# A change to a kernel

A Trainium2 kernel in raw Bass. Each change is traced through the code before it is run; then its result is given, and at the end why.

## The inputs

From the reference program:

~~~python
kernel_name = 'mk_audio_tower_d1_tok_audfeat512_r4_81dd2d'
~~~

The reference program's inputs, by name, type and shape:

~~~text
x: float32 [32, 125, 24]
L0_tok_W: float32 [128, 120]
L0_tok_b: float32 [128]
L0_tok_gamma: float32 [128]
L0_tok_beta: float32 [128]
L0_attn_Wq: float32 [128, 128]
L0_attn_bq: float32 [128]
L0_attn_Wk: float32 [128, 128]
L0_attn_bk: float32 [128]
L0_attn_Wv: float32 [128, 128]
L0_attn_bv: float32 [128]
L0_attn_Wo: float32 [128, 128]
L0_attn_bo: float32 [128]
L0_ffn_gate_w: float32 [16, 128]
L0_ffn_re_w1: float32 [16, 128, 512]
L0_ffn_re_b1: float32 [16, 512]
L0_ffn_re_w2: float32 [16, 512, 128]
L0_ffn_re_b2: float32 [16, 128]
L0_ffn_se_w1: float32 [2, 128, 512]
L0_ffn_se_b1: float32 [2, 512]
L0_ffn_se_w2: float32 [2, 512, 128]
L0_ffn_se_b2: float32 [2, 128]
~~~

## The kernel

This version passes the check below. Parts that the changes do not touch are left out, as marked.

~~~python
from contextlib import ExitStack
import concourse.bass as bass
from concourse import mybir
P = 128
F32 = mybir.dt.float32
ALU = mybir.AluOpType
ACT = mybir.ActivationFunctionType
AX = mybir.AxisListType
COLUMNS = [("tok_b", 1), ("tok_gamma", 1), ("tok_beta", 1), ("bk", 2), ("b1", 72)]
WIDE = [("wk", 256), ("wqv", 256), ("wo", 128), ("gate", 16), ("ident", 128), ("head_of", 16), ("rank", 16)]
ROWS = [("bqv", 256), ("bo", 128), ("ones", 128)]
def spans(groups):
    at, out = 0, {}
    for name, width in groups:
        out[name] = (at, at + width)
        at += width
    return out, at
def count(n, most):
    if isinstance(n, int):
        return None if n <= 0 else min(n, most)
    return n
def build(nc, xT, tok_w, columns, wide, rows, re_w1, re_w2, se_w1, se_w2, re_b2, se_b2, out):
    D, B, T = xT.shape
    CTX = tok_w.shape[0] // D
    S = T - CTX + 1
    C = tok_w.shape[1]
    H, DH = 8, 16
    HP = 2 * DH
    G = H * HP // P
    E, _, F = re_w1.shape
    SH = se_w1.shape[0]
    EX = E + SH
    FB = F // P
    K = 4
    CB = 4
    NCH = B // CB
    CW = CB * S
    BN_EPS = LN_EPS = 1e-5
    ATT_EPS = 1e-6
    col_at, col_n = spans(COLUMNS)
    wide_at, wide_n = spans(WIDE)
    row_at, row_n = spans(ROWS)
    with ExitStack() as ctx:
        def sb(name, shape):
            return ctx.enter_context(nc.sbuf_tensor(name, shape, F32))
        def sem(name):
            return ctx.enter_context(nc.semaphore(name))
        cols_sb = sb("cols_sb", [P, col_n])
        wide_sb = sb("wide_sb", [P, wide_n])
        rows_sb = sb("rows_sb", [1, row_n])
        tokw_sb = sb("tokw_sb", [CTX * D, C])
        w1_sb = sb("w1_sb", [P, EX, F])
        w2_sb = sb("w2_sb", [P, EX, FB, C])
        b2_sb = sb("b2_sb", [EX, C])
        xt_all = sb("xt_all", [P, B, S])
        hid_t = sb("hid_t", [P, B, S])
        y_all = sb("y_all", [S, B, C])
        bn_st = sb("bn_st", [P, NCH, 6])
        bn_mv = sb("bn_mv", [P, 2])
# ... lines 60 to 70 left out
        h2 = sb("h2", [S, 2, C])
        xln = sb("xln", [S, 2, C])
        xlnt = sb("xlnt", [P, 2, S])
        k_t = sb("k_t", [P, 4, G, S])
        q_sb = sb("q_sb", [S, 2, H, DH])
        kden = sb("kden", [S, 2, H])
        krec = sb("krec", [S, 2, H])
        qpad = sb("qpad", [S, 2, H, HP])
        q_t = sb("q_t", [P, 2, G, S])
        v_aug = sb("v_aug", [S, 4, H, DH + 1])
        smax = sb("smax", [S, 2, 2, 4])
        prob = sb("prob", [S, 2, 2, 4, S])
        prob_t = sb("prob_t", [S, 2, 2, 4, S])
        orec = sb("orec", [S, 2, H])
        onorm = sb("onorm", [S, 2, H, DH])
        o_t = sb("o_t", [P, 2, S])
        x2 = sb("x2", [S, 2, C])
        x2t = sb("x2t", [P, 2, S])
        logits = sb("logits", [S, B, E])
        left = sb("left", [S, B, E])
        hit = sb("hit", [S, B, E])
        pick = sb("pick", [S, K, B, E])
        top = sb("top", [S, K, B])
        first = sb("first", [S, B])
        zsum = sb("zsum", [S, B])
        zrec = sb("zrec", [S, B])
        gate_v = sb("gate_v", [S, K, B])
        comb = sb("comb", [S, B, EX])
        comb_b = sb("comb_b", [S, 2, EX])
        comb_t = sb("comb_t", [EX, 2, S])
        act_t = sb("act_t", [P, 2, FB, CW])
        ident = wide_sb[:, wide_at["ident"][0]:wide_at["ident"][1]]
        ident_s = ident[0:S, 0:S]
        wk = wide_sb[:, wide_at["wk"][0]:wide_at["wk"][1]].rearrange("p (g c) -> p g c", g=G)
        wqv = wide_sb[:, wide_at["wqv"][0]:wide_at["wqv"][1]]
        wo = wide_sb[:, wide_at["wo"][0]:wide_at["wo"][1]]
        gate_w = wide_sb[:, wide_at["gate"][0]:wide_at["gate"][1]]
        head_of = wide_sb[:, wide_at["head_of"][0]:wide_at["head_of"][1]].rearrange("p (g h) -> p g h", g=G)
        rank = wide_sb[0:S, wide_at["rank"][0]:wide_at["rank"][1]]
        bqv = rows_sb[0:1, row_at["bqv"][0]:row_at["bqv"][1]]
        bo = rows_sb[0:1, row_at["bo"][0]:row_at["bo"][1]]
        ones = rows_sb[0:1, row_at["ones"][0]:row_at["ones"][0] + S]
        def column(name, n=0):
            at = col_at[name][0] + n
            return cols_sb[:, at:at + 1]
        ps = ctx.enter_context(nc.psum_tensor("ps", [P, 8, 512], F32))
# ... lines 117 to 120 left out
        w_in = sem("w_in")
# ... lines 122 to 171 left out
        x2_sb = sem("x2_sb")
        x2t_psum = sem("x2t_psum")
# ... lines 174 to 182 left out
        cbt_sb = sem("cbt_sb")
        b2_psum = sem("b2_psum")
        b2_added = sem("b2_added")
        f1_psum = sem("f1_psum")
        f1_sb = sem("f1_sb")
        f2_psum = sem("f2_psum")
        f2_added = sem("f2_added")
        def after(eng, s, n, most=B, per=1):
            n = count(n, most)
            if n is not None:
                eng.wait_ge(s, n * per if per != 1 else n)
        def slots(eng, slot):
            lo = 4
            hi = B - 4
            for i in range(-4, lo):
                slot(i, i % 4)
            with eng.Fori(lo, hi - 3, 4) as i:
                for u in range(4):
                    slot(i + u, (lo + u) % 4)
            for i in range(hi, B + 1):
                slot(i, i % 4)
        def lives(b):
            return not isinstance(b, int) or 0 <= b < B
        def pairs(eng, step, lag, lo):
            for i in range(lo):
                step(i, i % 2)
            with eng.Fori(lo, B - 1, 2) as i:
                for u in range(2):
                    step(i + u, u)
            for i in range(B, B + lag):
                step(i, i % 2)
        block = ctx.enter_context(nc.Block())
        @block.sync
        def _(sp):
            for i in range(CTX):
                sp.dma_start(xt_all[i * D:(i + 1) * D, :, :], xT[:, :, i:i + S]).then_inc(frames_in, 16)
            sp.dma_start(wide_sb[:, :], wide).then_inc(params_in, 16)
            sp.dma_start(rows_sb[:, :], rows).then_inc(params_in, 16)
            for e in range(0, E, 4):
                sp.dma_start(w1_sb[:, e:e + 4, :], re_w1[e:e + 4].rearrange("e h f -> h e f")).then_inc(w_in, 16)
                sp.dma_start(w2_sb[:, e:e + 4, :, :].rearrange("p e c h -> p (e c) h"),
                             re_w2[e:e + 4].rearrange("e (c p) h -> p (e c) h", p=P)).then_inc(w_in, 16)
            sp.dma_start(w1_sb[:, E:EX, :], se_w1.rearrange("e h f -> h e f")).then_inc(w_in, 16)
            sp.dma_start(w2_sb[:, E:EX, :, :].rearrange("p e c h -> p (e c) h"),
                         se_w2.rearrange("e (c p) h -> p (e c) h", p=P)).then_inc(w_in, 16)
            sp.dma_start(b2_sb[0:E, :], re_b2).then_inc(w_in, 16)
            sp.dma_start(b2_sb[E:EX, :], se_b2).then_inc(w_in, 16)
            with sp.Fori(0, NCH) as c:
                sp.wait_ge(f2_added, c * (EX * CB) + EX * CB)
                sp.dma_start(out.rearrange("b t c -> t b c")[:, bass.ts(c, CB), :],
                             y_all[:, bass.ts(c, CB), :]).then_inc(stored, 16)
            sp.wait_ge(stored, 16 * NCH)
        W_ALL = 16 * (2 * E // 4 + 4)
        @block.gpsimd
        def _(pool):
            nc.gpsimd.memset(qpad[:, :, :, :], 0.0).then_inc(pads_zero, 1)
            nc.gpsimd.memset(v_aug[:, :, :, :], 1.0).then_inc(pads_zero, 1)
            nc.gpsimd.memset(comb[:, :, :], 1.0 / SH).then_inc(pads_zero, 1)
            def keep_h2(b, p):
                pool.wait_ge(h2_sb, b + 1)
                nc.gpsimd.tensor_copy(y_all[:, b, :], h2[:, p, :]).then_inc(h2_kept, 1)
            pairs(pool, keep_h2, 0, 0)
            def step(b, p):
                pool.wait_ge(x2t_sb, b + 1)
                nc.gpsimd.tensor_copy(xt_all[:, b, :], x2t[:, p, :]).then_inc(x2t_kept, 1)
            pairs(pool, step, 0, 0)
        @block.tensor
        def _(pe):
            pe.wait_ge(frames_in, 16 * CTX)
            pe.wait_ge(tokw_in, 32)
            def tok_chunk(c, p):
                after(pe, tok_sb, c - 1, NCH)
                nc.tensor.matmul(ps[:, p, 0:CW], tokw_sb[:, :], xt_all[0:CTX * D, bass.ts(c, CB), :],
                                 start=True, stop=True).then_inc(tok_psum, 1)
            tok_chunk(0, 0)
            tok_chunk(1, 1)
# ... lines 259 to 262 left out
            def turn_y(b, p):
                pe.wait_ge(yt_sb, b + 1)
                after(pe, st_step, b - 1)
                nc.tensor.transpose(ps[0:S, 2 + p, 0:C], yt[:, p, :], ident).then_inc(y_psum, 1)
            pairs(pe, turn_y, 0, 2)
            def slot(i, r):
                steady = not isinstance(i, int)
                def m0_free(x, o, k, q):
                    for s, n, per in ((x_t_sb, x, 1), (o_t_sb, o, 1), (k_sb, k, G), (q_t_sb, q, 1)):
                        if n is not None:
                            after(pe, s, n, per=per)
                def m1_free(ks, pr, qv, o):
                    for s, n, per in ((ks_read, ks, 1), (h2_sb, pr, 1), (qv_sb, qv, 2), (o_sb, o, 1)):
                        if n is not None:
                            after(pe, s, n, per=per)
# ... lines 278 to 290 left out
                def turn_prob(half):
                    b = i
                    if not lives(b):
                        return
                    pe.wait_ge(s_exp, 2 * b + half + 1)
                    after(pe, p_t_sb, 2 * b - 1 + half, 2 * B)
                    for n in range(4):
                        mm = nc.tensor.transpose(ps[0:S, 4 + half, n * S:(n + 1) * S],
                                                 prob[:, r % 2, half, n, :], ident_s)
                    mm.then_inc(p_t_psum, 1)
# ... lines 301 to 353 left out
                if lives(i):
# ... lines 355 to 357 left out
                    for half in range(2):
                        for n in range(4):
                            h = 4 * (n % 2) + 2 * half + n // 2
                            at = 264 + h * (DH + 1)
                            mm = nc.tensor.matmul(ps[0:S, M1, at:at + DH + 1], prob_t[:, r % 2, half, n, :],
                                                  v_aug[:, r % 4, h, :], start=True, stop=True)
                    mm.then_inc(o_psum, 1)
            slots(pe, slot)
            def gate_step(b, p):
                if lives(b):
                    pe.wait_ge(x2_sb, b + 1)
                    after(pe, x2t_sb, b - 1)
                    nc.tensor.transpose(ps[:, p, 0:S], x2[:, p, :], ident_s).then_inc(x2t_psum, 1)
                if lives(b - 1):
                    pe.wait_ge(x2t_sb, b)
                    after(pe, lg_sb, b - 2)
                    nc.tensor.matmul(ps[0:S, 3 - p, 0:E], x2t[:, 1 - p, :], gate_w,
                                     start=True, stop=True).then_inc(lg_psum, 1)
            pairs(pe, gate_step, 1, 4)
            pe.wait_ge(w_in, W_ALL)
            def bias_step(b, p):
                if lives(b):
                    pe.wait_ge(cb_sb, b + 1)
                    after(pe, cbt_sb, b - 1)
                    nc.tensor.transpose(ps[0:EX, 4 + p, 0:S], comb_b[:, p, :], ident_s).then_inc(cbt_psum, 1)
                if lives(b - 1):
                    pe.wait_ge(cbt_sb, b)
                    after(pe, b2_added, b - 2)
                    nc.tensor.matmul(ps[0:S, 7 - p, 0:C], comb_t[:, 1 - p, :], b2_sb[:, :],
                                     start=True, stop=True).then_inc(b2_psum, 1)
            pairs(pe, bias_step, 1, 4)
            pe.wait_ge(x2t_kept, B)
            pe.wait_ge(b2_added, B)
            def up(c, e, n):
                for fb in range(FB):
                    if fb == 0:
                        pass
                    v = count(n * FB + fb + 1 - FB, 10 ** 6)
                    if v is not None:
                        pe.wait_ge(f1_sb, v)
                    nc.tensor.matmul(ps[:, fb, 0:CW], w1_sb[:, e, fb * P:(fb + 1) * P],
                                     xt_all[:, bass.ts(c, CB), :], start=True, stop=True).then_inc(f1_psum, 1)
            def down(n, e):
                pe.wait_ge(f1_sb, n * FB + FB)
                v = count((n - 1) * CB, 10 ** 6)
                if v is not None:
                    pe.wait_ge(f2_added, v)
                for s in range(CB):
                    for fb in range(FB):
                        mm = nc.tensor.matmul(ps[0:S, 4 + e % 2, s * C:(s + 1) * C],
                                              act_t[:, e % 2, fb, s * S:(s + 1) * S], w2_sb[:, e, fb, :],
                                              start=(fb == 0), stop=(fb == FB - 1))
                    mm.then_inc(f2_psum, 1)
            def chunk(c):
                up(c, 0, c * EX)
                for e in range(EX):
                    if e + 1 < EX:
                        up(c, e + 1, c * EX + e + 1)
                    down(c * EX + e, e)
            chunk(0)
            with pe.Fori(1, NCH) as c:
                chunk(c)
        @block.scalar
        def _(act):
            act.dma_start(tokw_sb[:, :], tok_w).then_inc(tokw_in, 16)
            act.dma_start(cols_sb[:, :], columns).then_inc(tokw_in, 16)
            act.wait_ge(tokw_in, 32)
            with act.Fori(0, NCH - 1, 2) as c0:
                for u in range(2):
                    c = c0 + u
                    act.wait_ge(tok_psum, c + 1)
                    nc.scalar.activation(hid_t[:, bass.ts(c, CB), :].rearrange("p b s -> p (b s)"), ps[:, u, 0:CW],
                                         ACT.Relu, bias=column("tok_b")).then_inc(tok_sb, 1)
            act.wait_ge(bn_var, 1)
            nc.scalar.activation(bn_t[:, 1:2], bn_t[:, 0:1], ACT.Sqrt).then_inc(bn_std, 1)
            def keep_y(b, p):
                act.wait_ge(y_psum, b + 1)
                nc.scalar.copy(y_all[:, b, :], ps[0:S, 2 + p, 0:C]).then_inc(y_sb, 1)
            pairs(act, keep_y, 0, 0)
            act.wait_ge(var1, 1)
            nc.scalar.activation(std1[:, :], rstd1[:, :], ACT.Sqrt).then_inc(std1_ok, 1)
            act.wait_ge(params_in, 32)
            def slot(i, r):
                def exp(half):
                    b = i + 1
                    if lives(b):
                        act.wait_ge(s_sub, 2 * b + half + 1)
                        x = prob[:, (r + 1) % 2, half, :, :]
                        nc.scalar.activation(x, x, ACT.Exp).then_inc(s_exp, 1)
                def keep_prob_t(half):
                    b = i
                    if lives(b):
                        act.wait_ge(p_t_psum, 2 * b + half + 1)
                        after(act, o_psum, b - 1)
                        nc.scalar.copy(prob_t[:, r % 2, half, :, :].rearrange("s n t -> s (n t)"),
                                       ps[0:S, 4 + half, 0:4 * S]).then_inc(p_t_sb, 1)
                if lives(i + 3):
                    b = i + 3
                    act.wait_ge(x_t_psum, b + 1)
                    after(act, qv_psum, b - 1)
                    nc.scalar.copy(xlnt[:, (r + 3) % 2, :], ps[:, M0, 0:S]).then_inc(x_t_sb, 1)
                if lives(i - 1):
                    b = i - 1
                    act.wait_ge(o_t_psum, b + 1)
                    after(act, pr_psum, b - 1)
                    nc.scalar.copy(o_t[:, (r + 3) % 2, :], ps[:, M0, 0:S]).then_inc(o_t_sb, 1)
                exp(0)
                keep_prob_t(0)
                if lives(i + 3):
                    b = i + 3
                    act.wait_ge(k_psum, b + 1)
                    after(act, s_psum, 2 * b - 6, 2 * B)
                    for g in range(G):
                        nc.scalar.activation(k_t[:, (r + 3) % 4, g, :], ps[:, M0, g * S:(g + 1) * S], ACT.Relu,
                                             bias=column("bk", g)).then_inc(k_sb, 1)
                exp(1)
                keep_prob_t(1)
                if lives(i + 2):
                    b = i + 2
                    act.wait_ge(q_t_psum, b + 1)
                    after(act, s_psum, 2 * b - 2, 2 * B)
                    nc.scalar.copy(q_t[:, r % 2, :, :].rearrange("p g s -> p (g s)"),
                                   ps[:, M0, 0:G * S]).then_inc(q_t_sb, 1)
# ... lines 481 to 483 left out
            def keep_x2t(b, p):
                act.wait_ge(x2t_psum, b + 1)
                after(act, lg_psum, b - 1)
                after(act, x2t_kept, b - 1)
                nc.scalar.copy(x2t[:, p, :], ps[:, p, 0:S]).then_inc(x2t_sb, 1)
            pairs(act, keep_x2t, 0, 2)
            act.wait_ge(g_diff, 2)
            nc.scalar.activation(left[:, :, :], left[:, :, :], ACT.Exp).then_inc(g_exp, 1)
            nc.scalar.activation(gate_v[:, :, :], gate_v[:, :, :], ACT.Exp).then_inc(g_exp, 1)
            act.wait_ge(g_diff, 3)
            nc.scalar.activation(gate_v[:, :, :], gate_v[:, :, :], ACT.Exp).then_inc(g_exp, 1)
            def keep_comb_t(b, p):
                act.wait_ge(cbt_psum, b + 1)
                after(act, b2_psum, b - 1)
                nc.scalar.copy(comb_t[:, p, :], ps[0:EX, 4 + p, 0:S]).then_inc(cbt_sb, 1)
            pairs(act, keep_comb_t, 0, 2)
            def chunk(c):
                for e in range(EX):
                    n = c * EX + e
                    v = count((n - 1) * CB, 10 ** 6)
                    if v is not None:
                        act.wait_ge(f2_psum, v)
                    for fb in range(FB):
                        act.wait_ge(f1_psum, n * FB + fb + 1)
                        nc.scalar.activation(act_t[:, e % 2, fb, :], ps[:, fb, 0:CW], ACT.Gelu,
                                             bias=column("b1", e * FB + fb)).then_inc(f1_sb, 1)
            chunk(0)
            with act.Fori(1, NCH) as c:
                chunk(c)
        @block.vector
        def _(dve):
            v = nc.vector
            dve.wait_ge(tokw_in, 32)
            for c in range(NCH):
                dve.wait_ge(tok_sb, c + 1)
                v.bn_stats(bn_st[:, c, :], hid_t[:, c * CB:(c + 1) * CB, :].rearrange("p b s -> p (b s)"))\
                 .then_inc(tok_stats, 1)
            dve.wait_ge(tok_stats, NCH)
            v.bn_aggr(bn_mv[:, :], bn_st[:, :, :]).then_inc(bn_step, 1)
            dve.wait_ge(bn_step, 1)
            v.tensor_scalar(bn_t[:, 0:1], bn_mv[:, 1:2], BN_EPS, None, ALU.add).then_inc(bn_var, 1)
            dve.wait_ge(bn_std, 1)
            v.reciprocal(bn_t[:, 2:3], bn_t[:, 1:2]).then_inc(bn_step, 1)
            dve.wait_ge(bn_step, 2)
            v.tensor_tensor(bn_t[:, 2:3], bn_t[:, 2:3], column("tok_gamma"), ALU.mult).then_inc(bn_step, 1)
            dve.wait_ge(bn_step, 3)
            v.scalar_tensor_tensor(bn_t[:, 3:4], bn_mv[:, 0:1], bn_t[:, 2:3], column("tok_beta"),
                                   ALU.mult, ALU.subtract).then_inc(bn_step, 1)
# ... lines 532 to 564 left out
            def slot(i, r):
# ... lines 566 to 616 left out
                if lives(i):
# ... lines 618 to 623 left out
                    v.tensor_tensor(onorm[:, r % 2, :, :], o[:, :, 0:DH],
                                    orec[:, r % 2, :].unsqueeze(2).broadcast_to([S, H, DH]),
                                    ALU.mult).then_inc(o_sb, 1)
            slots(dve, slot)
            dve.wait_ge(h2_mv, B)
# ... lines 629 to 633 left out
            def gate_step(b, p):
                if lives(b):
                    after(dve, x2t_psum, b - 1)
                    v.tensor_scalar(x2[:, p, :], y_all[:, b, :], mean2[:, bass.ds(b, 1)], rstd2[:, bass.ds(b, 1)],
                                    ALU.subtract, ALU.mult).then_inc(x2_sb, 1)
                if lives(b - 2):
                    dve.wait_ge(lg_psum, b - 1)
                    v.tensor_copy(logits[:, b - 2, :], ps[0:S, 2 + p, 0:E]).then_inc(lg_sb, 1)
            pairs(dve, gate_step, 2, 4)
            dve.wait_ge(lg_sb, B)
            steps = [0]
            def then(ins):
                steps[0] += 1
                ins.then_inc(gstep, 1)
                dve.wait_ge(gstep, steps[0])
            wide3 = [S, B, E]
            then(v.tensor_copy(left[:, :, :], logits[:, :, :]))
            for k in range(K):
                then(v.tensor_reduce(top[:, k, :], left[:, :, :], AX.X, ALU.max))
                then(v.tensor_tensor(hit[:, :, :], left[:, :, :], top[:, k, :].unsqueeze(2).broadcast_to(wide3),
# ... lines 654 to 657 left out
                                     ALU.is_equal))
                then(v.scalar_tensor_tensor(left[:, :, :], pick[:, k, :, :], -3.0e38, left[:, :, :],
                                            ALU.mult, ALU.add))
            v.tensor_tensor(left[:, :, :], logits[:, :, :], top[:, 0, :].unsqueeze(2).broadcast_to(wide3),
                            ALU.subtract).then_inc(g_diff, 1)
            v.tensor_tensor(gate_v[:, :, :], top[:, :, :], top[:, 0, :].unsqueeze(1).broadcast_to([S, K, B]),
                            ALU.subtract).then_inc(g_diff, 1)
            dve.wait_ge(g_exp, 2)
            then(v.tensor_reduce(zsum[:, :], left[:, :, :], AX.X, ALU.add))
# ... lines 667 to 670 left out
            v.tensor_tensor(gate_v[:, :, :], gate_v[:, :, :], first[:, :].unsqueeze(1).broadcast_to([S, K, B]),
                            ALU.subtract).then_inc(g_diff, 1)
            dve.wait_ge(g_exp, 3)
            then(v.tensor_reduce(zsum[:, :], gate_v[:, :, :].rearrange("s k b -> s b k"), AX.X, ALU.add))
# ... lines 675 to 679 left out
                then(v.tensor_tensor(dst, pick[:, k, :, :], gate_v[:, k, :].unsqueeze(2).broadcast_to(wide3), ALU.mult))
                if k:
                    then(v.tensor_tensor(comb[:, :, 0:E], comb[:, :, 0:E], hit[:, :, :], ALU.add))
            def bias_step(b, p):
                if lives(b):
                    after(dve, cbt_psum, b - 1)
                    v.tensor_copy(comb_b[:, p, :], comb[:, b, :]).then_inc(cb_sb, 1)
                if lives(b - 2):
                    d = b - 2
                    dve.wait_ge(b2_psum, d + 1)
                    v.tensor_tensor(y_all[:, d, :], ps[0:S, 6 + p, 0:C], y_all[:, d, :], ALU.add).then_inc(b2_added, 1)
            pairs(dve, bias_step, 2, 4)
            dve.wait_ge(b2_added, B)
            def chunk(c):
                for e in range(EX):
                    n = c * EX + e
                    dve.wait_ge(f2_psum, n * CB + CB)
                    if e:
                        dve.wait_ge(f2_added, n * CB)
                    for s in range(CB):
                        b = c * CB + s
                        v.scalar_tensor_tensor(y_all[:, b, :], ps[0:S, 4 + e % 2, s * C:(s + 1) * C],
                                               comb[:, b, e:e + 1], y_all[:, b, :],
                                               ALU.mult, ALU.add).then_inc(f2_added, 1)
            chunk(0)
            with dve.Fori(1, NCH) as c:
                chunk(c)
def kernel(**inputs):
    import numpy as np
    import concourse.bacc as bacc
    from concourse import mybir as mb
    from concourse.bass_utils import run_bass_kernel_spmd
    a = {k: np.asarray(v) for k, v in inputs.items()}
    H, DH = 8, 16
    C = a["L0_tok_W"].shape[0]
    E, _, F = a["L0_ffn_re_w1"].shape
    B, T, D = a["x"].shape
    f32 = np.float32
    def padded_heads(w):
        o = np.zeros(w.shape[:-1] + (H, 2 * DH), f32)
        o[..., :DH] = w.reshape(w.shape[:-1] + (H, DH))
        return o.reshape(w.shape[:-1] + (2 * H * DH,))
    head_of = np.zeros((2, P, H), f32)
    for h in range(H):
        head_of[h // 4, 32 * (h % 4):32 * (h % 4) + DH, h] = 1.0
    b1 = np.concatenate([a["L0_ffn_re_b1"], a["L0_ffn_se_b1"]]).reshape(-1, P).T
    columns = np.concatenate([a["L0_tok_b"][:, None], a["L0_tok_gamma"][:, None], a["L0_tok_beta"][:, None],
                              padded_heads(a["L0_attn_bk"]).reshape(2, P).T, b1], axis=1)
    wide = np.concatenate([padded_heads(a["L0_attn_Wk"].T), a["L0_attn_Wq"].T, a["L0_attn_Wv"].T, a["L0_attn_Wo"].T,
                           a["L0_ffn_gate_w"].T, np.eye(P, dtype=f32),
                           head_of.transpose(1, 0, 2).reshape(P, 2 * H),
                           np.broadcast_to(np.arange(E, 0, -1, dtype=f32), (P, E))], axis=1)
    rows = np.concatenate([a["L0_attn_bq"], a["L0_attn_bv"], a["L0_attn_bo"], np.ones(P, f32)])[None, :]
    arrays = {"xT": a["x"].transpose(2, 0, 1), "tok_w": a["L0_tok_W"].T, "columns": columns, "wide": wide,
              "rows": rows, "re_w1": a["L0_ffn_re_w1"], "re_w2": a["L0_ffn_re_w2"], "se_w1": a["L0_ffn_se_w1"],
              "se_w2": a["L0_ffn_se_w2"], "re_b2": a["L0_ffn_re_b2"], "se_b2": a["L0_ffn_se_b2"]}
    arrays = {k: np.ascontiguousarray(v) for k, v in arrays.items()}
    nc = bacc.Bacc("TRN2", target_bir_lowering=False, num_devices=1)
    args = [nc.dram_tensor(k, v.shape, mb.dt.from_np(v.dtype), kind="ExternalInput").ap() for k, v in arrays.items()]
    S = T - a["L0_tok_W"].shape[1] // D + 1
    args.append(nc.dram_tensor("y", (B, S, C), mb.dt.float32, kind="ExternalOutput").ap())
    build(nc, *args)
    return run_bass_kernel_spmd(nc, [arrays], core_ids=[0]).results[0]["y"]
~~~

## The check

Each version is built for the chip and then run in the instruction-level simulator with its race detector on. The run must end, and the outputs must be finite and agree with the reference within bounds. A version can fail by a data race, a semaphore race, a deadlock, NaN or inf, wrong values, a read of memory that it has not written, or a refusal by the build. The simulator fills memory that was never written with NaN and refuses most reads of bytes that still belong to an earlier tile.

## Change 1, to the kernel above

~~~diff
--- before.py
+++ after.py
@@ -6,9 +6,10 @@
 ALU = mybir.AluOpType
 ACT = mybir.ActivationFunctionType
 AX = mybir.AxisListType
-COLUMNS = [("tok_b", 1), ("tok_gamma", 1), ("tok_beta", 1), ("bk", 2), ("b1", 72)]
-WIDE = [("wk", 256), ("wqv", 256), ("wo", 128), ("gate", 16), ("ident", 128), ("head_of", 16), ("rank", 16)]
-ROWS = [("bqv", 256), ("bo", 128), ("ones", 128)]
+COLUMNS = [("tok_b", 1), ("tok_gamma", 1), ("tok_beta", 1), ("bk", 2), ("b1", 8)]
+WIDE = [("wk", 256), ("wqv", 256), ("wo", 128), ("gate", 16), ("ident", 128), ("head_of", 16), ("rank", 16),
+        ("before", 128), ("every", 128), ("before_e", 256)]
+ROWS = [("bqv", 256), ("bo", 128), ("ones", 128), ("tile_no", 136)]
 def spans(groups):
     at, out = 0, {}
     for name, width in groups:
@@ -19,7 +20,7 @@
     if isinstance(n, int):
         return None if n <= 0 else min(n, most)
     return n
-def build(nc, xT, tok_w, columns, wide, rows, re_w1, re_w2, se_w1, se_w2, re_b2, se_b2, out):
+def build(nc, xT, tok_w, columns, wide, rows, re_w1, re_w2, se_w1, se_w2, re_b2, se_b2, re_b1, out):
     D, B, T = xT.shape
     CTX = tok_w.shape[0] // D
     S = T - CTX + 1
@@ -35,6 +36,11 @@
     CB = 4
     NCH = B // CB
     CW = CB * S
+    N = B * S
+    TS = P
+    NT = (K * N + E * (TS - 1)) // TS
+    WE = F + FB + FB * C
+    MAGIC = 12582912.0
     BN_EPS = LN_EPS = 1e-5
     ATT_EPS = 1e-6
     col_at, col_n = spans(COLUMNS)
@@ -49,11 +55,14 @@
         wide_sb = sb("wide_sb", [P, wide_n])
         rows_sb = sb("rows_sb", [1, row_n])
         tokw_sb = sb("tokw_sb", [CTX * D, C])
-        w1_sb = sb("w1_sb", [P, EX, F])
-        w2_sb = sb("w2_sb", [P, EX, FB, C])
+        w_all = sb("w_all", [P, E, WE])
+        w1_sb = sb("w1_sb", [P, SH, F])
+        w2_sb = sb("w2_sb", [P, SH, FB, C])
         b2_sb = sb("b2_sb", [EX, C])
         xt_all = sb("xt_all", [P, B, S])
-        hid_t = sb("hid_t", [P, B, S])
+        store = sb("store", [P, B * C])
+        hid_t = store[:, 0:B * S].rearrange("p (b s) -> p b s", b=B)
+        x2_all = store[0:S, :].rearrange("p (b c) -> p b c", b=B)
         y_all = sb("y_all", [S, B, C])
         bn_st = sb("bn_st", [P, NCH, 6])
         bn_mv = sb("bn_mv", [P, 2])
@@ -71,7 +80,12 @@
         h2 = sb("h2", [S, 2, C])
         xln = sb("xln", [S, 2, C])
         xlnt = sb("xlnt", [P, 2, S])
-        k_t = sb("k_t", [P, 4, G, S])
+        w_t = sb("w_t", [P, 4, WE])
+        w_flat = w_t[:, :, :].rearrange("p n w -> p (n w)")
+        prob = w_flat[0:S, 0:16 * S].rearrange("s (p h n t) -> s p h n t", p=2, h=2, n=4)
+        prob_t = w_flat[0:S, 16 * S:32 * S].rearrange("s (p h n t) -> s p h n t", p=2, h=2, n=4)
+        hg_t = sb("hg_t", [P, 4, FB, TS])
+        k_t = hg_t[:, :, :, :].rearrange("p n f t -> p (n f t)")[:, 0:4 * G * S].rearrange("p (n g s) -> p n g s", n=4, g=G)
         q_sb = sb("q_sb", [S, 2, H, DH])
         kden = sb("kden", [S, 2, H])
         krec = sb("krec", [S, 2, H])
@@ -79,17 +93,18 @@
         q_t = sb("q_t", [P, 2, G, S])
         v_aug = sb("v_aug", [S, 4, H, DH + 1])
         smax = sb("smax", [S, 2, 2, 4])
-        prob = sb("prob", [S, 2, 2, 4, S])
-        prob_t = sb("prob_t", [S, 2, 2, 4, S])
         orec = sb("orec", [S, 2, H])
         onorm = sb("onorm", [S, 2, H, DH])
         o_t = sb("o_t", [P, 2, S])
         x2 = sb("x2", [S, 2, C])
         x2t = sb("x2t", [P, 2, S])
-        logits = sb("logits", [S, B, E])
-        left = sb("left", [S, B, E])
-        hit = sb("hit", [S, B, E])
-        pick = sb("pick", [S, K, B, E])
+        BE = B * E
+        pick = w_flat[0:S, 0:K * BE].rearrange("s (k b e) -> s k b e", k=K, b=B)
+        logits, left, hit = (w_flat[0:S, (K + n) * BE:(K + n + 1) * BE].rearrange("s (b e) -> s b e", b=B)
+                             for n in range(3))
+        h_flat = hg_t[:, :, :, :].rearrange("p n f t -> p (n f t)")
+        chosen = h_flat[0:S, 0:BE].rearrange("s (b e) -> s b e", b=B)
+        upto = h_flat[0:S, BE:3 * BE].rearrange("s (n b e) -> s n b e", n=2, b=B)
         top = sb("top", [S, K, B])
         first = sb("first", [S, B])
         zsum = sb("zsum", [S, B])
@@ -99,6 +114,24 @@
         comb_b = sb("comb_b", [S, 2, EX])
         comb_t = sb("comb_t", [EX, 2, S])
         act_t = sb("act_t", [P, 2, FB, CW])
+        zeros = sb("zeros", [P, 4 * C])
+        total = sb("total", [S, E])
+        tiles_of = sb("tiles_of", [S, E])
+        tile_pairs = sb("tile_pairs", [S, E, E])
+        tile_at = sb("tile_at", [S, E])
+        tile_end = sb("tile_end", [S, E])
+        slot_at = sb("slot_at", [S, E])
+        slot_f = sb("slot_f", [S, K, B])
+        slot_u = ctx.enter_context(nc.sbuf_tensor("slot_u", [S, K, B], mybir.dt.uint32))
+        tile_e = sb("tile_e", [1, NT])
+        tile_u = ctx.enter_context(nc.sbuf_tensor("tile_u", [1, NT], mybir.dt.int32))
+        xg = sb("xg", [P, 4, C])
+        xg_t = sb("xg_t", [P, 4, TS])
+        yg = sb("yg", [P, 4, C])
+        back = act_t[0:S, :, :, :].rearrange("s u f w -> s (u f w)")[:, 0:4 * K * C]\
+            .rearrange("s (n k c) -> s n k c", n=4, k=K)
+        slots_x = nc.dram_tensor("slots_x", [NT * TS, C], F32, kind="Internal").ap()
+        slots_y = nc.dram_tensor("slots_y", [NT * TS, C], F32, kind="Internal").ap()
         ident = wide_sb[:, wide_at["ident"][0]:wide_at["ident"][1]]
         ident_s = ident[0:S, 0:S]
         wk = wide_sb[:, wide_at["wk"][0]:wide_at["wk"][1]].rearrange("p (g c) -> p g c", g=G)
@@ -107,6 +140,10 @@
         gate_w = wide_sb[:, wide_at["gate"][0]:wide_at["gate"][1]]
         head_of = wide_sb[:, wide_at["head_of"][0]:wide_at["head_of"][1]].rearrange("p (g h) -> p g h", g=G)
         rank = wide_sb[0:S, wide_at["rank"][0]:wide_at["rank"][1]]
+        before = wide_sb[0:S, wide_at["before"][0]:wide_at["before"][0] + S]
+        every = wide_sb[0:S, wide_at["every"][0]:wide_at["every"][0] + S]
+        before_e = wide_sb[0:S, wide_at["before_e"][0]:wide_at["before_e"][1]].rearrange("p (e f) -> p e f", e=E)
+        tile_no = rows_sb[0:1, row_at["tile_no"][0]:row_at["tile_no"][1]]
         bqv = rows_sb[0:1, row_at["bqv"][0]:row_at["bqv"][1]]
         bo = rows_sb[0:1, row_at["bo"][0]:row_at["bo"][1]]
         ones = rows_sb[0:1, row_at["ones"][0]:row_at["ones"][0] + S]
@@ -183,6 +220,26 @@
         cbt_sb = sem("cbt_sb")
         b2_psum = sem("b2_psum")
         b2_added = sem("b2_added")
+        zero_sb = sem("zero_sb")
+        zero_out = sem("zero_out")
+        x2_kept = sem("x2_kept")
+        chosen_ok = sem("chosen_ok")
+        ranks_psum = sem("ranks_psum")
+        slots_ok = sem("slots_ok")
+        tiles_ok = sem("tiles_ok")
+        scattered = sem("scattered")
+        xg_in = [sem(f"xg_in{n}") for n in range(4)]
+        w_t_sb = sem("w_t_sb")
+        xg_psum = sem("xg_psum")
+        xg_sb = sem("xg_sb")
+        up_psum = sem("up_psum")
+        up_sb = sem("up_sb")
+        down_psum = sem("down_psum")
+        yg_sb = sem("yg_sb")
+        yg_out = [sem(f"yg_out{n}") for n in range(4)]
+        back_in = [sem(f"back_in{n}") for n in range(4)]
+        part = sem("part")
+        y_done = sem("y_done")
         f1_psum = sem("f1_psum")
         f1_sb = sem("f1_sb")
         f2_psum = sem("f2_psum")
@@ -211,6 +268,18 @@
                     step(i + u, u)
             for i in range(B, B + lag):
                 step(i, i % 2)
+        def slots_of_tiles(eng, slot):
+            lo = 4
+            hi = lo + (NT - 2 - lo) // 4 * 4
+            for i in range(-2, lo):
+                slot(i, i % 4)
+            with eng.Fori(lo, hi - 3, 4) as i:
+                for u in range(4):
+                    slot(i + u, u)
+            for i in range(hi, NT):
+                slot(i, i % 4)
+        def has(t):
+            return not isinstance(t, int) or 0 <= t < NT
         block = ctx.enter_context(nc.Block())
         @block.sync
         def _(sp):
@@ -219,25 +288,55 @@
             sp.dma_start(wide_sb[:, :], wide).then_inc(params_in, 16)
             sp.dma_start(rows_sb[:, :], rows).then_inc(params_in, 16)
             for e in range(0, E, 4):
-                sp.dma_start(w1_sb[:, e:e + 4, :], re_w1[e:e + 4].rearrange("e h f -> h e f")).then_inc(w_in, 16)
-                sp.dma_start(w2_sb[:, e:e + 4, :, :].rearrange("p e c h -> p (e c) h"),
-                             re_w2[e:e + 4].rearrange("e (c p) h -> p (e c) h", p=P)).then_inc(w_in, 16)
-            sp.dma_start(w1_sb[:, E:EX, :], se_w1.rearrange("e h f -> h e f")).then_inc(w_in, 16)
-            sp.dma_start(w2_sb[:, E:EX, :, :].rearrange("p e c h -> p (e c) h"),
+                sp.dma_start(w_all[:, e:e + 4, 0:F], re_w1[e:e + 4].rearrange("e h f -> h e f")).then_inc(w_in, 16)
+                for c in range(FB):
+                    sp.dma_start(w_all[:, e:e + 4, F + FB + c * C:F + FB + (c + 1) * C],
+                                 re_w2[e:e + 4, c * P:(c + 1) * P].rearrange("e p h -> p e h")).then_inc(w_in, 16)
+            sp.dma_start(w_all[:, :, F:F + FB], re_b1).then_inc(w_in, 16)
+            sp.dma_start(w1_sb[:, :, :], se_w1.rearrange("e h f -> h e f")).then_inc(w_in, 16)
+            sp.dma_start(w2_sb[:, :, :, :].rearrange("p e c h -> p (e c) h"),
                          se_w2.rearrange("e (c p) h -> p (e c) h", p=P)).then_inc(w_in, 16)
             sp.dma_start(b2_sb[0:E, :], re_b2).then_inc(w_in, 16)
             sp.dma_start(b2_sb[E:EX, :], se_b2).then_inc(w_in, 16)
+            sp.wait_ge(zero_sb, 1)
+            per = NT * TS * C // P
+            sp.dma_start(slots_x.rearrange("(p n) c -> p (n c)", p=P).rearrange("p (r w) -> p r w", w=4 * C),
+                         zeros[:, :].unsqueeze(1).broadcast_to([P, per // (4 * C), 4 * C])).then_inc(zero_out, 16)
+            sp.wait_ge(scattered, 16 * K * B)
+            def load(t, r):
+                after(sp, xg_psum, t - 3, NT)
+                sp.dma_start(xg[:, r, :], slots_x[bass.ts(t, TS), :]).then_inc(xg_in[r], 16)
+            def save(t, r):
+                sp.wait_ge(yg_sb, t + 1)
+                sp.dma_start(slots_y[bass.ts(t, TS), :], yg[:, r, :]).then_inc(yg_out[r], 16)
+            def slot(i, r):
+                if has(i + 4) or i < 0:
+                    if isinstance(i, int) and i == -2:
+                        for t in range(2):
+                            load(t, t)
+                    load(i + 4, r)
+                if has(i):
+                    save(i, r)
+            lo, hi = 4, 4 + (NT - 4 - 4) // 4 * 4
+            for i in range(-2, lo):
+                slot(i, i % 4)
+            with sp.Fori(lo, hi - 3, 4) as i:
+                for u in range(4):
+                    slot(i + u, u)
+            for i in range(hi, NT):
+                slot(i, i % 4)
             with sp.Fori(0, NCH) as c:
-                sp.wait_ge(f2_added, c * (EX * CB) + EX * CB)
+                sp.wait_ge(y_done, c * CB + CB)
                 sp.dma_start(out.rearrange("b t c -> t b c")[:, bass.ts(c, CB), :],
                              y_all[:, bass.ts(c, CB), :]).then_inc(stored, 16)
             sp.wait_ge(stored, 16 * NCH)
-        W_ALL = 16 * (2 * E // 4 + 4)
+        W_ALL = 16 * (E // 4 * (1 + FB) + 1 + 4)
         @block.gpsimd
         def _(pool):
             nc.gpsimd.memset(qpad[:, :, :, :], 0.0).then_inc(pads_zero, 1)
             nc.gpsimd.memset(v_aug[:, :, :, :], 1.0).then_inc(pads_zero, 1)
             nc.gpsimd.memset(comb[:, :, :], 1.0 / SH).then_inc(pads_zero, 1)
+            nc.gpsimd.memset(zeros[:, :], 0.0).then_inc(zero_sb, 1)
             def keep_h2(b, p):
                 pool.wait_ge(h2_sb, b + 1)
                 nc.gpsimd.tensor_copy(y_all[:, b, :], h2[:, p, :]).then_inc(h2_kept, 1)
@@ -245,7 +344,24 @@
             def step(b, p):
                 pool.wait_ge(x2t_sb, b + 1)
                 nc.gpsimd.tensor_copy(xt_all[:, b, :], x2t[:, p, :]).then_inc(x2t_kept, 1)
+                nc.gpsimd.tensor_copy(x2_all[:, b, :], x2[:, p, :]).then_inc(x2_kept, 1)
             pairs(pool, step, 0, 0)
+            pool.wait_ge(x2_kept, B)
+            pool.wait_ge(zero_out, 16)
+            pool.wait_ge(slots_ok, 1)
+            for b in range(B):
+                for k in range(K):
+                    pool.indirect_dma_start(slots_x, bass.IndirectOffsetOnAxis(ap=slot_u[:, k, b:b + 1], axis=0),
+                                            x2_all[:, b, :], None).then_inc(scattered, 16)
+            for r in range(4):
+                pool.wait_ge(yg_out[r], 16 * ((NT - r + 3) // 4))
+            for b in range(B):
+                if b >= 4:
+                    pool.wait_ge(y_done, b - 3)
+                for k in range(K):
+                    pool.indirect_dma_start(back[:, b % 4, k, :], None, slots_y,
+                                            bass.IndirectOffsetOnAxis(ap=slot_u[:, k, b:b + 1], axis=0))\
+                        .then_inc(back_in[b % 4], 16)
         @block.tensor
         def _(pe):
             pe.wait_ge(frames_in, 16 * CTX)
@@ -374,6 +490,10 @@
                     nc.tensor.matmul(ps[0:S, 3 - p, 0:E], x2t[:, 1 - p, :], gate_w,
                                      start=True, stop=True).then_inc(lg_psum, 1)
             pairs(pe, gate_step, 1, 4)
+            pe.wait_ge(chosen_ok, 1)
+            flat = chosen[:, :, :].rearrange("s b e -> s (b e)")
+            nc.tensor.matmul(ps[0:S, 6, 0:B * E], before, flat, start=True, stop=True).then_inc(ranks_psum, 1)
+            nc.tensor.matmul(ps[0:S, 7, 0:B * E], every, flat, start=True, stop=True).then_inc(ranks_psum, 1)
             pe.wait_ge(w_in, W_ALL)
             def bias_step(b, p):
                 if lives(b):
@@ -409,14 +529,39 @@
                                               start=(fb == 0), stop=(fb == FB - 1))
                     mm.then_inc(f2_psum, 1)
             def chunk(c):
-                up(c, 0, c * EX)
-                for e in range(EX):
-                    if e + 1 < EX:
-                        up(c, e + 1, c * EX + e + 1)
-                    down(c * EX + e, e)
+                up(c, 0, c * SH)
+                for e in range(SH):
+                    if e + 1 < SH:
+                        up(c, e + 1, c * SH + e + 1)
+                    down(c * SH + e, e)
             chunk(0)
             with pe.Fori(1, NCH) as c:
                 chunk(c)
+            pe.wait_ge(f2_added, NCH * SH * CB)
+            def slot(i, r):
+                if has(i + 2):
+                    t, q = i + 2, (r + 2) % 4
+                    pe.wait_ge(xg_in[q], 16 * (t // 4 + 1) if isinstance(t, int) else t * 4 + (16 - 4 * q))
+                    after(pe, xg_sb, t - 1, NT)
+                    nc.tensor.transpose(ps[:, q % 2, 0:TS], xg[:, q, :], ident).then_inc(xg_psum, 1)
+                if has(i + 1):
+                    t, q = i + 1, (r + 1) % 4
+                    pe.wait_ge(xg_sb, t + 1)
+                    pe.wait_ge(w_t_sb, t + 1)
+                    after(pe, up_sb, (t - 1), NT)
+                    for fb in range(FB):
+                        mm = nc.tensor.matmul(ps[:, 2 + q % 2, fb * TS:(fb + 1) * TS], w_t[:, q, fb * P:(fb + 1) * P],
+                                              xg_t[:, q, :], start=True, stop=True)
+                    mm.then_inc(up_psum, 1)
+                if has(i):
+                    pe.wait_ge(up_sb, i + 1)
+                    after(pe, yg_sb, i - 1, NT)
+                    for fb in range(FB):
+                        at = F + FB + fb * C
+                        mm = nc.tensor.matmul(ps[:, 4 + r % 2, 0:C], hg_t[:, r, fb, :], w_t[:, r, at:at + C],
+                                              start=(fb == 0), stop=(fb == FB - 1))
+                    mm.then_inc(down_psum, 1)
+            slots_of_tiles(pe, slot)
         @block.scalar
         def _(act):
             act.dma_start(tokw_sb[:, :], tok_w).then_inc(tokw_in, 16)
@@ -498,8 +643,8 @@
                 nc.scalar.copy(comb_t[:, p, :], ps[0:EX, 4 + p, 0:S]).then_inc(cbt_sb, 1)
             pairs(act, keep_comb_t, 0, 2)
             def chunk(c):
-                for e in range(EX):
-                    n = c * EX + e
+                for e in range(SH):
+                    n = c * SH + e
                     v = count((n - 1) * CB, 10 ** 6)
                     if v is not None:
                         act.wait_ge(f2_psum, v)
@@ -510,6 +655,16 @@
             chunk(0)
             with act.Fori(1, NCH) as c:
                 chunk(c)
+            def slot(i, r):
+                if has(i + 1):
+                    t, q = i + 1, (r + 1) % 4
+                    act.wait_ge(up_psum, t + 1)
+                    after(act, down_psum, t - 3, NT)
+                    for fb in range(FB):
+                        g = nc.scalar.activation(hg_t[:, q, fb, :], ps[:, 2 + q % 2, fb * TS:(fb + 1) * TS], ACT.Gelu,
+                                                 bias=w_t[:, q, F + fb:F + fb + 1])
+                    g.then_inc(up_sb, 1)
+            slots_of_tiles(act, slot)
         @block.vector
         def _(dve):
             v = nc.vector
@@ -647,6 +802,41 @@
                 ins.then_inc(gstep, 1)
                 dve.wait_ge(gstep, steps[0])
             wide3 = [S, B, E]
+            def slots_of_tokens():
+                dve.wait_ge(ranks_psum, 2)
+                cnt = ps[0:S, 7, 0:B * E].rearrange("s (b e) -> s b e", e=E)
+                rank_in = ps[0:S, 6, 0:B * E].rearrange("s (b e) -> s b e", e=E)
+                then(v.tensor_copy(upto[:, 0, :, :], cnt))
+                a, d = 0, 1
+                while d < B:
+                    then(v.tensor_tensor(upto[:, 1 - a, d:B, :], upto[:, a, d:B, :], upto[:, a, 0:B - d, :], ALU.add))
+                    then(v.tensor_copy(upto[:, 1 - a, 0:d, :], upto[:, a, 0:d, :]))
+                    a, d = 1 - a, 2 * d
+                then(v.tensor_scalar(total[:, :], upto[:, a, B - 1, :], 1.0 / TS, (TS - 1) / (2.0 * TS),
+                                     ALU.mult, ALU.add))
+                then(v.tensor_scalar(total[:, :], total[:, :], MAGIC, None, ALU.add))
+                then(v.tensor_scalar(tiles_of[:, :], total[:, :], MAGIC, None, ALU.subtract))
+                then(v.tensor_tensor(tile_pairs[:, :, :], before_e, tiles_of[:, :].unsqueeze(1).broadcast_to([S, E, E]),
+                                     ALU.mult))
+                then(v.tensor_reduce(tile_at[:, :], tile_pairs[:, :, :], AX.X, ALU.add))
+                then(v.tensor_tensor(tile_end[:, :], tile_at[:, :], tiles_of[:, :], ALU.add))
+                then(v.tensor_scalar(slot_at[:, :], tile_at[:, :], float(TS), None, ALU.mult))
+                o = 1 - a
+                then(v.tensor_tensor(upto[:, o, :, :], upto[:, a, :, :], cnt, ALU.subtract))
+                then(v.tensor_tensor(upto[:, o, :, :], upto[:, o, :, :], rank_in, ALU.add))
+                then(v.tensor_tensor(upto[:, o, :, :], upto[:, o, :, :],
+                                     slot_at[:, :].unsqueeze(1).broadcast_to([S, B, E]), ALU.add))
+                for k in range(K):
+                    then(v.tensor_tensor(hit[:, :, :], pick[:, k, :, :], upto[:, o, :, :], ALU.mult))
+                    then(v.tensor_reduce(slot_f[:, k, :], hit[:, :, :], AX.X, ALU.add))
+                v.tensor_copy(slot_u[:, :, :], slot_f[:, :, :]).then_inc(slots_ok, 1)
+                ended = act_t[0:1, :, :, :].rearrange("o u f w -> o (u f w)")[:, 0:NT * E]\
+                    .rearrange("o (t e) -> o t e", e=E)
+                then(v.tensor_tensor(ended, tile_end[0:1, :].unsqueeze(1).broadcast_to([1, NT, E]),
+                                     tile_no.unsqueeze(2).broadcast_to([1, NT, E]), ALU.is_le))
+                then(v.tensor_reduce(tile_e[:, :], ended, AX.X, ALU.add))
+                v.tensor_scalar(tile_u[:, :], tile_e[:, :], float(E - 1), None, ALU.min).then_inc(tiles_ok, 1)
+                dve.wait_ge(tiles_ok, 1)
             then(v.tensor_copy(left[:, :, :], logits[:, :, :]))
             for k in range(K):
                 then(v.tensor_reduce(top[:, k, :], left[:, :, :], AX.X, ALU.max))
@@ -658,6 +848,9 @@
                                      ALU.is_equal))
                 then(v.scalar_tensor_tensor(left[:, :, :], pick[:, k, :, :], -3.0e38, left[:, :, :],
                                             ALU.mult, ALU.add))
+            then(v.tensor_tensor(chosen[:, :, :], pick[:, 0, :, :], pick[:, 1, :, :], ALU.add))
+            then(v.tensor_tensor(chosen[:, :, :], chosen[:, :, :], pick[:, 2, :, :], ALU.add))
+            v.tensor_tensor(chosen[:, :, :], chosen[:, :, :], pick[:, 3, :, :], ALU.add).then_inc(chosen_ok, 1)
             v.tensor_tensor(left[:, :, :], logits[:, :, :], top[:, 0, :].unsqueeze(2).broadcast_to(wide3),
                             ALU.subtract).then_inc(g_diff, 1)
             v.tensor_tensor(gate_v[:, :, :], top[:, :, :], top[:, 0, :].unsqueeze(1).broadcast_to([S, K, B]),
@@ -680,6 +873,7 @@
                 then(v.tensor_tensor(dst, pick[:, k, :, :], gate_v[:, k, :].unsqueeze(2).broadcast_to(wide3), ALU.mult))
                 if k:
                     then(v.tensor_tensor(comb[:, :, 0:E], comb[:, :, 0:E], hit[:, :, :], ALU.add))
+            slots_of_tokens()
             def bias_step(b, p):
                 if lives(b):
                     after(dve, cbt_psum, b - 1)
@@ -691,19 +885,47 @@
             pairs(dve, bias_step, 2, 4)
             dve.wait_ge(b2_added, B)
             def chunk(c):
-                for e in range(EX):
-                    n = c * EX + e
+                for e in range(SH):
+                    n = c * SH + e
                     dve.wait_ge(f2_psum, n * CB + CB)
                     if e:
                         dve.wait_ge(f2_added, n * CB)
                     for s in range(CB):
                         b = c * CB + s
                         v.scalar_tensor_tensor(y_all[:, b, :], ps[0:S, 4 + e % 2, s * C:(s + 1) * C],
-                                               comb[:, b, e:e + 1], y_all[:, b, :],
+                                               1.0 / SH, y_all[:, b, :],
                                                ALU.mult, ALU.add).then_inc(f2_added, 1)
             chunk(0)
             with dve.Fori(1, NCH) as c:
                 chunk(c)
+            def slot(i, r):
+                if has(i + 2):
+                    t, q = i + 2, (r + 2) % 4
+                    e = dve.value_load(tile_u[0:1, bass.ds(t, 1)], min_val=0, max_val=E - 1)
+                    after(dve, down_psum, t - 3, NT)
+                    v.tensor_copy(w_t[:, q, :], w_all[:, e, :]).then_inc(w_t_sb, 1)
+                    dve.wait_ge(xg_psum, t + 1)
+                    after(dve, up_psum, t - 3, NT)
+                    v.tensor_copy(xg_t[:, q, :], ps[:, q % 2, 0:TS]).then_inc(xg_sb, 1)
+                if has(i):
+                    dve.wait_ge(down_psum, i + 1)
+                    if not (isinstance(i, int) and i < 4):
+                        dve.wait_ge(yg_out[r], 16 * (i // 4) if isinstance(i, int) else i * 4 - 4 * r)
+                    v.tensor_copy(yg[:, r, :], ps[:, 4 + r % 2, 0:C]).then_inc(yg_sb, 1)
+            slots_of_tiles(dve, slot)
+            def combine(b, r):
+                dve.wait_ge(back_in[r], 16 * b + (64 - 16 * r))
+                for k in range(K):
+                    ins = v.scalar_tensor_tensor(y_all[:, b, :], back[:, r, k, :], gate_v[:, k, bass.ds(b, 1)],
+                                                 y_all[:, b, :], ALU.mult, ALU.add)
+                    if k < K - 1:
+                        ins.then_inc(part, 1)
+                        dve.wait_ge(part, b * (K - 1) + (k + 1))
+                    else:
+                        ins.then_inc(y_done, 1)
+            with dve.Fori(0, B - 3, 4) as b:
+                for u in range(4):
+                    combine(b + u, u)
 def kernel(**inputs):
     import numpy as np
     import concourse.bacc as bacc
@@ -722,17 +944,21 @@
     head_of = np.zeros((2, P, H), f32)
     for h in range(H):
         head_of[h // 4, 32 * (h % 4):32 * (h % 4) + DH, h] = 1.0
-    b1 = np.concatenate([a["L0_ffn_re_b1"], a["L0_ffn_se_b1"]]).reshape(-1, P).T
+    b1 = a["L0_ffn_se_b1"].reshape(-1, P).T
+    re_b1 = a["L0_ffn_re_b1"].reshape(E, F // P, P).transpose(2, 0, 1)
     columns = np.concatenate([a["L0_tok_b"][:, None], a["L0_tok_gamma"][:, None], a["L0_tok_beta"][:, None],
                               padded_heads(a["L0_attn_bk"]).reshape(2, P).T, b1], axis=1)
     wide = np.concatenate([padded_heads(a["L0_attn_Wk"].T), a["L0_attn_Wq"].T, a["L0_attn_Wv"].T, a["L0_attn_Wo"].T,
                            a["L0_ffn_gate_w"].T, np.eye(P, dtype=f32),
                            head_of.transpose(1, 0, 2).reshape(P, 2 * H),
-                           np.broadcast_to(np.arange(E, 0, -1, dtype=f32), (P, E))], axis=1)
-    rows = np.concatenate([a["L0_attn_bq"], a["L0_attn_bv"], a["L0_attn_bo"], np.ones(P, f32)])[None, :]
+                           np.broadcast_to(np.arange(E, 0, -1, dtype=f32), (P, E)),
+                           np.triu(np.ones((P, P), f32), 1), np.ones((P, P), f32),
+                           np.broadcast_to(np.tril(np.ones((E, E), f32), -1).reshape(1, -1), (P, E * E))], axis=1)
+    rows = np.concatenate([a["L0_attn_bq"], a["L0_attn_bv"], a["L0_attn_bo"], np.ones(P, f32),
+                           np.arange(136, dtype=f32)])[None, :]
     arrays = {"xT": a["x"].transpose(2, 0, 1), "tok_w": a["L0_tok_W"].T, "columns": columns, "wide": wide,
               "rows": rows, "re_w1": a["L0_ffn_re_w1"], "re_w2": a["L0_ffn_re_w2"], "se_w1": a["L0_ffn_se_w1"],
-              "se_w2": a["L0_ffn_se_w2"], "re_b2": a["L0_ffn_re_b2"], "se_b2": a["L0_ffn_se_b2"]}
+              "se_w2": a["L0_ffn_se_w2"], "re_b2": a["L0_ffn_re_b2"], "se_b2": a["L0_ffn_se_b2"], "re_b1": re_b1}
     arrays = {k: np.ascontiguousarray(v) for k, v in arrays.items()}
     nc = bacc.Bacc("TRN2", target_bir_lowering=False, num_devices=1)
     args = [nc.dram_tensor(k, v.shape, mb.dt.from_np(v.dtype), kind="ExternalInput").ap() for k, v in arrays.items()]
~~~

### Trace

**Step 1. The diff, hunk by hunk.**
- Constants: `b1` shrinks from 72 to 8 columns, `wide` gains `before`, `every` and `before_e`, `rows` gains `tile_no` (136).
- Sizes: `N`, `TS`, `NT`, `WE`, `MAGIC`.
- SBUF: `w_all`, small `w1_sb`/`w2_sb`, `store` (holds `hid_t`, later `x2_all`), `w_t` (holds `prob`, `prob_t`, later `pick`, `logits`, `left`, `hit`), `hg_t` (holds `k_t`, later `chosen`, `upto`), `xg`, `xg_t`, `yg`, `back` inside `act_t`.
- DRAM: `slots_x`, `slots_y`. About 27 new semaphores.
- Sync: new weight loads, zero fill, loads and saves per tile, output gated on `y_done`.
- Pool: `zeros`, a second copy per token `x2` to `x2_all`, then scatter and gather.
- Tensor: two rank matmuls (banks 6, 7), shared experts only in `chunk`, a tile pipeline on banks 0 to 5.
- Scalar: Gelu per tile. Vector: `chosen`, `slots_of_tokens`, the tile slot, `combine`.
- Host arrays to match.

**Step 2. Shapes.** (E + SH)·FB = 72 and SH·FB = 8 with E = 16 give FB = 4, SH = 2, EX = 18, F = 512. C = 128. `tile_no` is broadcast to `[1, NT, E]`, so NT must be 136; B = 32 and S = 121 give N = 3872 and (15488 + 2032)//128 = 136. B·E = 512 fits one bank. `wide` is 816 + 512 = 1328 columns on both sides and `rows` 648 on both sides. These shapes agree.

**Step 3. Space.** The large buffers are `w_all` 65792 bytes, `w_t` 16448, `store` 16384, `y_all` 16384, `xt_all` 15488, `act_t` 15488 and `hg_t` 8192. With every visible smaller buffer the sum is about 202500 bytes, against roughly 212900 usable. Some names in lines 60 to 70 are left out, so the total cannot be closed exactly, but about 10 KB remains.

**Step 4. Aliases.** `prob` and `prob_t` end at 3872 of the 4112 floats in `w_flat`. Is `logits` (2048 to 2560) written while `prob_t` is still read? Its writer waits `lg_psum`, posted by a matmul after all `slots` matmuls, and the Trainium skill's TensorE page says matmuls complete in program order. Closed. `chosen` and `upto` over `k_t` close by the same chain. `ended` in `act_t` is reduced under `then` before `b2_added` lets PE, and thus ACT, refill `act_t`. `back` is written only after all `yg_out` counts, which lie after the last shared-expert matmul.

**Step 5. Weight count.** There are 4·(1 + 4) + 1 + 4 = 25 loads, and `W_ALL` is 16·25 = 400. DVE reads `w_all` after `b2_added`, which hangs on PE's `pe.wait_ge(w_in, W_ALL)`. Agreed.

**Step 6. The added Pool read of `x2`.** The new line is `nc.gpsimd.tensor_copy(x2_all[:, b, :], x2[:, p, :]).then_inc(x2_kept, 1)`, after `pool.wait_ge(x2t_sb, b + 1)`. `x2` has two slots, and the writer is DVE's `gate_step`: `after(dve, x2t_psum, b - 1)` and then `v.tensor_scalar(x2[:, p, :], ...)`. What holds DVE back from slot 0 at token 2 until Pool has read token 0?

At b = 2 DVE waits `x2t_psum >= 1`: PE has transposed token 0. Pool's read of token 0 needs `x2t_sb >= 1`, posted by ACT only after it has waited for that same transpose and copied bank 0. So `x2t_psum = 1` releases the DVE write immediately, while Pool still waits for ACT and then for its own preceding `xt_all` copy.

Does an earlier DVE wait supply the order? DVE's previous iteration, b = 1, has no logits part, since `lives(-1)` is false. At b = 2 the `lg_psum` wait stands after the `x2` write. Nothing reaches Pool.

Middle trip, b = 10: DVE waits `x2t_psum >= 9`; the preceding iteration waited `lg_psum >= 8`, which covers token 7. Through `x2t_sb` it reaches ACT's token 7 copy, whose `after(act, x2t_kept, b - 1)` covers only Pool's `xt_all` copy of token 5. The conflicting Pool read is token 8 in slot 0. Not ordered.

Last trip, b = 31: the DVE write follows `x2t_psum >= 30`; Pool's read of token 29 in slot 1 follows `x2t_sb >= 30`. Not ordered either. `x2_kept` is waited for only at `pool.wait_ge(x2_kept, B)`, by Pool itself. Both functions are printed in full and the diff does not touch DVE's. This is a write-after-read hazard on SBUF between DVE and Pool: before the change Pool's `step` read only `x2t`, whose reuse ACT guarded with `x2t_kept`.

**Step 7. Slot arithmetic.** The tile count is total/128 + 127/256, rounded through `MAGIC`: 1 gives 0.504, so 1; 128 gives 1.496, so 1; 129 gives 1.504, so 2. Correct. `tile_u` is waited through `tiles_ok` before `value_load`.

**Step 8. Tile pipeline.** Here hi = 132. Sync loads tiles 0, 1, 2 at i = −2 and tile 3 at −1; at i = 0 it loads tile 4 after `xg_psum >= 1`. The `Fori` ends with i + u = 131, loading tile 135. `xg_in[q]` for t = 4k + q is 16(k + 1). DVE's `yg_out[r]` wait is 16k. Each slot has its own semaphore with one DMA in flight. Pool's final wait is 16·34 for every r. No cycle appears.

**Step 9. Banks.** Transposes use 0 and 1, up matmuls 2 and 3, down matmuls 4 and 5. PE waits `f2_added >= 64` first. Reuse of 0/1 needs `xg_sb >= t - 1`, of 2/3 `up_sb >= t - 1`, of 4/5 `yg_sb >= i - 1`; each frees the bank of two tiles earlier. Ranks in banks 6 and 7 are read under `then` before the first `cb_sb`, so the bias matmuls follow. These hold.

**Step 10. Scatter and gather.** Scatter waits `zero_out`, `slots_ok` and `x2_kept`; the loads wait 16·K·B on `scattered`. `back_in[r]` for b = 4k + r waits 64(k + 1), with reuse guarded by `y_done >= b - 3`. Counts agree.

**Step 11. Weighing.** The routing, counts and aliases hold. The missing order on `x2` in step 6 exists from token 2 to token 31 and is independent of timing luck, since the DVE write is released by an event that precedes Pool's release. Wrong `x2_all` values could follow, but the race detector should report the overlapping accesses first. A build refusal of the indirect DMA or `value_load` remains a small possibility. The forecast is a data race on `x2` between Pool's copy and DVE's normalisation.

Verdict before the run: it fails with a data race (chance of passing: 4 in 100).

### Result

The version failed with a data race.

~~~text
RaceCondition: Single-core race (core 0)
READ(x2) without proper synchronization with prior op WRITE(x2) which is DVE instruction #608, but this READ is only synchronized with DVE instructions through #606.
Prior Instruction I-3881 : DVE TensorScalarPtr wait:S[x2t_psum]>=1 out=[dt.float32@x2_set:[[256, 121], [1, 128]]] in=[dt.float32@y_all_set+256:[[4096, 121], [1, 128]], dt.float32@mean2_set+2:[[32, 121], [1, 1]], dt.float32@rstd2_set+2:[[32, 121], [1, 1]]] op0=AluOpType.subtract reverse0=False op1=AluOpType.mult reverse1=False apply_transpose=False is_tensor_scalar_addr=False is_scalar_tensor_tensor=False is_tensor_tensor_scan=False negate_second_output=False  update:S[x2_sb]++1
Current Instruction I-272 :  PL TensorCopy out=[dt.float32@store_set:R[Pool_tmp_277][[4096, 121], [1, 128]]] in=[dt.float32@x2_set:[[256, 121], [1, 128]]]  update:S[x2_kept]++1
~~~

## Trying a fix

Step 6 found this fault. DVE #608, released by `x2t_psum>=1`, overwrites `x2` slot 0 for token 2 (`mean2_set+2`), while Pool's added copy I-272 still has to read that slot. `gate_step` must also wait for `x2_kept` to reach `b - 1`.

~~~diff
--- before.py
+++ after.py
@@ -790,4 +790,5 @@
                 if lives(b):
                     after(dve, x2t_psum, b - 1)
+                    after(dve, x2_kept, b - 1)
                     v.tensor_scalar(x2[:, p, :], y_all[:, b, :], mean2[:, bass.ds(b, 1)], rstd2[:, bass.ds(b, 1)],
                                     ALU.subtract, ALU.mult).then_inc(x2_sb, 1)
~~~

Before token b is written, `x2_kept >= b - 1` puts Pool's read of token b - 2 behind DVE, in the straight trips and in the loop. That read needs only tokens that DVE has already released, so no cycle arises, and no space is added. The remaining risk is a fault hidden behind this one: the detector may object to the many indirect DMAs on `slots_x`, or a left-out line may matter. Passing is more likely. Chance of passing: 80 in 100.

The patched version passed the check.

The run confirms that the wait on `x2_kept` removes the reported race and that no second fault shows in the simulator; the patched version was not run on a chip. The patch cures the fault: token b waits for Pool's copy of token b - 2, the slot's previous content. It keeps every part of the change and gives up only DVE's freedom to refill a slot before that copy.

## Why change 1 failed

The rule is in the code: a reused slot's next writer must be ordered after the slot's readers on every other engine, by a wait or a chain of waits. Before the change PE's transpose was the slot's reader, so `x2t_psum` sufficed.

A chip could be harmed: the Trainium skill's architecture page says engines run in parallel and synchronize only through semaphores, so rows of token 2 could be scattered as token 0's (a token here is one index `b`, with 121 rows).

The trace in hindsight. The forecast was right, by the right cause, and step 6 decided it; its middle and last trips hold when recounted. Step 1 is off: "About 27 new semaphores"; the list makes 29, 17 single ones and three groups of four. The other counts hold: 136 tiles, 25 loads, `W_ALL` 400, `hi` 132, about 202500 bytes. Step 3 rested partly on lines left out. The patched version settles step 11's doubt over a build refusal of `value_load` or the indirect DMA, and the space total, for the build and simulator.

To carry over. When a change adds a reader on another engine to a buffer with reused slots, check that the slot's next writer is ordered after that reader too, by a wait for its own count or through a chain of waits that reaches it. A wait for the earlier reader's count does not suffice by itself.
